# A change to a kernel

A Trainium2 kernel in raw Bass. Each change is traced through the code before it is run; then its result is given, and at the end why.

## The inputs

From the reference program:

~~~python
kernel_name = 'mk_seq_postln_d2_jaxref_r4_341c7e'
~~~

The reference program's inputs, by name, type and shape:

~~~text
L0_attn_x: float32 [4, 512, 512]
L0_attn_qk_w: float32 [512, 512]
L0_attn_vg_w: float32 [1024, 512]
L0_attn_o_w: float32 [512, 512]
L0_attn_a_w: float32 [16, 512]
L0_attn_b_w: float32 [16, 512]
L0_attn_b_bias: float32 [16]
L0_attn_beta_bias: float32 [16]
L0_attn_A_log: float32 [16]
L0_attn_dt_bias: float32 [16]
L0_attn_q_conv_w: float32 [256, 1, 4]
L0_attn_k_conv_w: float32 [256, 1, 4]
L0_attn_v_conv_w: float32 [512, 1, 4]
L0_ffn_gate_weight: float32 [8, 512]
L0_ffn_gate_up_weights: float32 [8, 704, 512]
L0_ffn_down_weights: float32 [8, 512, 352]
L0_ffn_shared_gate_up: float32 [1408, 512]
L0_ffn_shared_down: float32 [512, 704]
L1_attn_in_proj_w: float32 [2048, 512]
L1_attn_conv_w: float32 [1024, 4]
L1_attn_conv_b: float32 [1024]
L1_attn_x_proj_w: float32 [160, 1024]
L1_attn_dt_proj_w: float32 [1024, 128]
L1_attn_dt_proj_b: float32 [1024]
L1_attn_A_log: float32 [1024, 16]
L1_attn_D: float32 [1024]
L1_attn_out_proj_w: float32 [512, 1024]
L1_ffn_W_up: float32 [2048, 512]
L1_ffn_W_gate: float32 [2048, 512]
L1_ffn_W_down: float32 [512, 2048]
~~~

## The kernel

This version passes the check below. Parts that the changes do not touch are left out, as marked.

~~~python
from contextlib import ExitStack
import numpy as np
import concourse.bass as bass
from concourse import mybir
F32 = mybir.dt.float32
F32R = mybir.dt.float32r
BF16 = mybir.dt.bfloat16
U32 = mybir.dt.uint32
ALU = mybir.AluOpType
ACT = mybir.ActivationFunctionType
AX_X = mybir.AxisListType.X
ds = bass.ds
P = 128
B, T, D = 4, 512, 512
KT = D // P
NTOK = B * T
H, DK, DV = 16, 16, 32
CH = 16
NCH = T // CH
HG = 2
TL = HG * B
SCALE = DK ** -0.5
NQKV = 8
NPROJ = 12
E, FE = 8, 352
# ... lines 26 to 29 left out
BLK = 2 * P
NBLK = (2 * NTOK - E) // BLK + E
NH = 2 * NBLK
# ... lines 33 to 46 left out
    def link(self, ins):
        self.n += 1
        ins.then_inc(self.sem, 1)
        self.eng.wait_ge(self.sem, self.base + self.n)
def build(nc, a, out):
    ctx = ExitStack()
    with ctx:
# ... lines 54 to 94 left out
        KQ = view(0, 8192, "p (s l t) -> p s l t", s=2, l=TL)
        QT = view(8192, 4096, "p (l t) -> p l t", l=TL)
        LT = view(12288, 4096, "p (l t) -> p l t", l=TL)
        LTB = view(16384, 4096, "p (l t) -> p l t", l=TL)
        O = view(12288, 8192, "p (g h t) -> p g h t", g=HG, h=8)
        MT = view(20480, 4096, "p (l t) -> p l t", l=TL)
        AT = view(24576, 4096, "p (l t) -> p l t", l=TL)
        xin = view(20480, 8192, "p (k t) -> p k t", k=KT)
        V = view(28672, 8192, "p (l c v) -> p l c v", l=TL, c=NCH)
        V16 = view(28672, 8192, "p (g n v) -> p g n v", g=HG, n=B * NCH)
        wproj = view(28672, 6144, "p (c k m) -> p c k m", c=NPROJ, k=KT)
        vtok = view(28672 + 6144, 2048, "p (t c) -> p t c", t=KT)
        EX = 36864
        acc = view(EX, 1024, "p (s t) -> p s t", s=2)
        qks = view(EX + 1024, 2048, "p (c t) -> p c t", c=4)
        sq = view(EX + 3072, 2048, "p (c t) -> p c t", c=4)
        gst = view(EX + 5120, 2048, "p (c t) -> p c t", c=4)
        vst = view(EX + 7168, 2048, "p (c t) -> p c t", c=4)
        rows = view(EX + 9216, 1024, "p (s t) -> p s t", s=2)
# ... lines 114 to 122 left out
        tmpA = sb("tmpA", [P, 4, 512])
        dec = sb("dec", [P, 4, TL * NCH])
        bcol, nbg, gC, dcol = (dec[:, i].rearrange("p (l c) -> p l c", l=TL) for i in range(4))
        tA = tmpA[:].rearrange("p a t -> p (a t)")
        S = tA[:, 0:512].rearrange("p (s l v) -> p s l v", s=2, l=TL)
        R = tA[:, 512:1024].rearrange("p (s l v) -> p s l v", s=2, l=TL)
        Vn = tA[:, 1024:1536].rearrange("p (s l v) -> p s l v", s=2, l=TL)
        kst = tA[:, 1536:1792].rearrange("p (g m) -> p g m", g=HG)
# ... lines 131 to 137 left out
        selk = const(2 * 32).rearrange("p (c h) -> p c h", c=2)
        selkT = const(2 * P).rearrange("p (c m) -> p c m", c=2)
        bones = const(P)
        delta = const(T)
# ... lines 142 to 145 left out
        convw = const(NQKV * 4).rearrange("p (c j) -> p c j", c=NQKV)
        hp = const(4)
# ... lines 148 to 152 left out
        epsc = sb("epsc", [P, 4])
# ... lines 154 to 158 left out
        negA = sb("negA", [H, 1])
        bb = sb("bb", [48, 1])
        wab2 = sb("wab2", [P, KT, 48])
        psum = ctx.enter_context(nc.psum_tensor("psum", [P, 8, 512], F32))
        g_scr = scratch("g_scr", (B, P, 4 * T))
        v_tok = scratch("v_tok", (B, T, H * DV))
        w_exp = scratch("w_exp", (E, P, WGU))
        x_scr = scratch("x_scr", (NBLK * BLK, D))
        o_scr = scratch("o_scr", (NBLK * BLK, D))
        o_fm = scratch("o_fm", (B, H * DV, T))
        m_scr = scratch("m_scr", (P, TL * T))
        t_scr = scratch("t_scr", (P, TL * T))
        names = """consts xload wload conv_mm first_ok conv_ok qs_ok g_mm g_free g_out vt_out ab_mm gt_mm gt_a gt_d
        gt_row sq_ok nrm_mm std_ok rinv_ok bc_mm bc_used ab_used dch ach pch ini kx_ok g1_mm g_ev m_out
        m_in t_out t_in v_in pt_ok kx2_ok qx_ok tx_ok ax_ok kt_mm kdx_ok ks_mm r_ok tr_mm vn_ok st_mm
        s_ok o_mm o_ok osq_ok ostd_ok og_ok ms_mm kst_ok kst_mm xl_in on2 orv y_mm x_ok zr_out rl_out mk_ok sc_out gt_in0 gt_in1 ln_mean ln_c
# ... lines 175 to 187 left out
        for new, old, at in (
                ("xt_mm", "conv_mm", NQKV * B), ("xt_ok", "first_ok", NQKV * B), ("rk_mm", "gt_mm", B), ("sl_ok", "gt_row", B),
                ("rk_ini", "sq_ok", B), ("sh_mm", "nrm_mm", B), ("sx_ok", "std_ok", B), ("wh_ok", "rinv_ok", B),
                ("wl_ok", "bc_mm", 4 * B), ("bx_mm", "g_mm", 8 * B), ("bxh_ok", "ab_mm", 2 * B), ("bxl_ok", "gt_a", 2 * B),
                ("bg_mm", "gt_d", 2 * B), ("bu_mm", "qs_ok", NQKV * B), ("bs_ok", "kx_ok", NCH), ("ba_ok", "kx2_ok", NCH),
# ... lines 193 to 197 left out
                ("tg_in3", "o_out0", 16), ("td_in0", "o_out1", 16), ("td_in1", "o_out2", 16), ("oo_out0", "g_out", 64), ("oo_out1", "vt_out", 64)):
            renew(new, old, at)
        lnsq = tmpA[:]
# ... lines 201 to 227 left out
        both = view(46336, 128, "p (t e) -> p t e", t=NT)
# ... lines 229 to 233 left out
        jota = view(47008, NBLK)
        c_of, nb_of, cb_of, st_of, ones8 = (view(47032 + E * i, E) for i in range(5))
        eidf = view(47072, NBLK)
        slot_i = r_ix[:].rearrange("p t e -> p (t e)")
        eid_i = sb("eid_i", [P, NBLK], U32)
# ... lines 239 to 250 left out
        spe = tmpA[:].rearrange("p c t -> p (c t)")
# ... lines 252 to 283 left out
        def root_act(act, q):
            act.wait_ge(s["ln_var"], q + 1)
            nc.scalar.activation(lnstd, psum[:, 7], ACT.Sqrt, bias=epsc[:, 1:2]).then_inc(s["ln_std"], 1)
# ... lines 287 to 289 left out
        def center_dve(dve, q):
            v = nc.vector
            xb = x[:, :, (q % B) * T:(q % B + 1) * T]
            dve.wait_ge(s["ln_mean"], q + 1)
            v.tensor_tensor(xb, xb, psum[:, 7].unsqueeze(1).broadcast_to([P, KT, T]), ALU.subtract).then_inc(s["ln_c"], 1)
# ... lines 295 to 297 left out
        def root_inverse_dve(dve, q):
            dve.wait_ge(s["ln_std"], q + 1)
            nc.vector.reciprocal(lnrs, lnstd).then_inc(s["ln_c2"], 1)
        def apply_scale_dve(dve, q):
            xb = x[:, :, (q % B) * T:(q % B + 1) * T]
            dve.wait_ge(s["ln_c2"], q + 1)
            nc.vector.tensor_tensor(xb, xb, lnrs.unsqueeze(1).broadcast_to([P, KT, T]), ALU.mult).then_inc(s["ln_done"], 1)
# ... lines 305 to 307 left out
        def mean_pe(pe, q):
            mm = nc.tensor.matmul
            pe.wait_ge(s["x_ok"], q + 1)
            xb = x[:, :, (q % B) * T:(q % B + 1) * T]
            for k in range(KT):
                ins = mm(psum[:, 7], onesd[:], xb[:, k], start=(k == 0), stop=(k == KT - 1))
# ... lines 314 to 321 left out
        def prepare_sync(sp, part):
            if part < 3:
                for k in range(8 * part, min(8 * part + 8, NBLK)):
                    sp.dma_start(x_scr[BLK * k:BLK * k + BLK].rearrange("(p r) c -> p r c", p=P),
                                 LT[:, 3].unsqueeze(1).broadcast_to([P, 2, D])).then_inc(s["zr_out"], 16)
# ... lines 327 to 336 left out
        def moe_sync(sp):
            def shared(n):
                i, u, back = n % SC, n % 4, 4 if n < NA else 2
                if n in (NA, NA + 1):
                    wait(sp, "bd_mm", 2 * (NBLK - 1))
# ... lines 342 to 377 left out
            for k in range(NBLK):
                if k + 2 < NBLK:
# ... lines 380 to 385 left out
            store(NBLK - 1)
# ... lines 387 to 400 left out
        UN = 4 * NS
# ... lines 402 to 416 left out
        def scan_sync(sp):
# ... lines 418 to 429 left out
            def fill_bc(k):
                if k >= RING:
                    sp.wait_ge(s["hc_ok"], k - RING + 1)
                rows = bc_scr[k // UN].rearrange("(w n) t -> n w t", w=2)[unit(k % UN)[1]]
                sp.dma_start(BC[:, k % RING], rows.partition_broadcast(P)).then_inc(bc_in[k % RING][0], 16)
# ... lines 435 to 478 left out
        def route_consts_pool(pool):
# ... lines 480 to 487 left out
            g.iota(jota, [[1, NBLK]], base=0, channel_multiplier=0, allow_small_or_imprecise_dtypes=True).then_inc(s["rk_ini"], 1)
        def moe_pool(pool):
# ... lines 490 to 497 left out
            wait(pool, "oo_out0", 16 * ((NBLK + 1) // 2))
            wait(pool, "oo_out1", 16 * (NBLK // 2))
# ... lines 500 to 506 left out
            def add_rows(b):
                for t in range(4):
                    i = 4 * b + t
                    wait(pool, "cm_a", 2 * i + 2)
                    nc.gpsimd.tensor_tensor(ytk[:, t], ytk[:, t], G[b][:, t, 1], ALU.add).then_inc(s["cm_ok"], 1)
# ... lines 512 to 543 left out
        def route_exp(act, b):
            act.wait_ge(s["rt_d"], b + 1)
            nc.scalar.activation(r_e, r_e, ACT.Exp).then_inc(s["rt_a"], 1)
        def moe_act(act):
# ... lines 548 to 558 left out
            def round_x(b):
                if b == 2:
                    wait(act, "bd_mm", 2 * (NBLK - 1))
                if b == 3:
                    wait(act, "wl_ok", 4 * NBLK)
# ... lines 564 to 598 left out
            def scale_rows(i):
# ... lines 600 to 603 left out
                for w, o in ((0, ytk[:, t]), (1, G[b][:, t, 1])):
                    nc.scalar.activation(o, G[b][:, t, w], ACT.Identity, scale=wtop[:, w, i:i + 1]).then_inc(s["cm_a"], 1)
# ... lines 606 to 620 left out
            for h in range(NH):
# ... lines 622 to 625 left out
                if nx < NBLK:
# ... lines 627 to 631 left out
                if nx < NBLK:
# ... lines 633 to 649 left out
        def scan_act(act):
            act.sem_inc(s["dt_ok"], 2)
            ch = Chain(act, s["ach2"])
            ch.link(nc.scalar.activation(negA2[:], malog.rearrange("p c n -> p (c n)"), ACT.Exp))
            ch.link(nc.scalar.mul(negA2[:], negA2[:], -1.0))
            ch.link(nc.scalar.mul(dtb2[:], mamc[:, :, 5], 2.0))
            def first_tap(b, c):
# ... lines 657 to 661 left out
                nc.scalar.activation(cacc[:, c % 2], psum[:, 4 + c % 2], ACT.Identity, scale=mamc[:, c, 3:4],
                                     bias=mamc[:, c, 4:5]).then_inc(s["c_first"], 1)
# ... lines 664 to 676 left out
            def dt_in(b, c0):
                for c in (c0, c0 + 1):
# ... lines 679 to 681 left out
                    nc.scalar.activation(dt[:, b % 2, c], psum[:, 4 + c % 2], ACT.Identity, bias=dtb2[:, c:c + 1]).then_inc(s["dt_ok"], 1)
            def exp_half(b, h):
# ... lines 684 to 686 left out
                ch.link(nc.scalar.activation(spe, dt[:, b % 2, 4 * h:4 * h + 4].rearrange("p c t -> p (c t)"), ACT.Abs))
                nc.scalar.activation(spe, spe, ACT.Exp, scale=-1.0).then_inc(s["sp_a"], 1)
            def log_half(b, h):
                act.wait_ge(s["sp_d"], 2 * b + h + 1)
                nc.scalar.activation(spu, spu, ACT.Ln).then_inc(s["sp_a"], 1)
            def decays(b, i):
# ... lines 693 to 695 left out
                for t in range(2):
# ... lines 697 to 699 left out
                    nc.scalar.activation(psum[:, 2 + t], dt[:, b % 2, j + t], ACT.Exp, scale=negA2[:, at:at + 1]).then_inc(s["da_ok"], 1)
# ... lines 701 to 763 left out
        def weight_sums_act(act):
# ... lines 765 to 774 left out
            for j in range(12):
                act.wait_ge(s[f"ab_in{j % 3}"], 16 * (j // 3 + 1))
                nc.scalar.activation(absw[j % 3], absw[j % 3], ACT.Abs, accum_out=tsc[:, j:j + 1]).then_inc(s["ab_ok"], 1)
# ... lines 778 to 780 left out
        def ternary_act(act):
            act.sem_inc(s["t_s"], 1)
            act.sem_inc(s["t_up"], 1)
            def silu(n):
                act.wait_ge(s["t_act"], n + 1)
                act.wait_ge(s["t_g"], n + 1)
                nc.scalar.activation(ts[:, n % 2], psum[:, GT_BANK[n % 2]], ACT.Silu, scale=tsc[:, 15:16]).then_inc(s["t_s"], 1)
            def up(n):
                act.wait_ge(s["t_u"], n + 1)
                nc.scalar.activation(tu[:, n % 2], psum[:, 5], ACT.Identity, scale=tsc[:, 16:17]).then_inc(s["t_up"], 1)
# ... lines 791 to 825 left out
            for i in range(2):
                half = slice(256 * i, 256 * i + 256)
                act.wait_ge(s["ln_var"], q + 1 + i)
                nc.scalar.activation(lnstd[:, half], psum[:, 7 - i, 0:256], ACT.Sqrt, bias=epsc[:, 1:2]).then_inc(s["ln_std"], 1)
        def route_dve(dve, b, ch):
# ... lines 831 to 837 left out
            v.tensor_tensor(r_e, r_top, r_top[:, :, 0:1].broadcast_to([P, 4, E]), ALU.subtract).then_inc(s["rt_d"], 1)
# ... lines 839 to 842 left out
            v.tensor_tensor(both[:, tb], hot[:, 0, tb], hot[:, 1, tb], ALU.add).then_inc(s["mk_ok"], 1)
            dve.wait_ge(s["rt_a"], b + 1)
            ch.link(v.tensor_reduce(r_sum, r_e, AX_X, ALU.add))
            ch.link(v.reciprocal(wtop[:, 0, tb], r_sum))
            ch.link(v.tensor_tensor(wtop[:, 1, tb], r_e[:, :, 1], wtop[:, 0, tb], ALU.mult))
        def slots_dve(dve, ch):
# ... lines 849 to 857 left out
            ch.link(v.tensor_tensor_scan(cum.rearrange(flat), rmask.rearrange(flat), tot, 0.0, ALU.mult, ALU.add))
# ... lines 859 to 862 left out
            ch.link(v.tensor_reduce(nb_of, up, AX_X, ALU.add))
            ch.link(v.tensor_tensor_scan(cb_of, ones8, nb_of, 0.0, ALU.mult, ALU.add))
            ch.link(v.tensor_tensor(st_of, cb_of, nb_of, ALU.subtract))
            ch.link(v.tensor_tensor(cum, cum, tot_e, ALU.subtract))
            ch.link(v.scalar_tensor_tensor(out=cum, in0=st_of.unsqueeze(2).broadcast_to([P, E, NT]), scalar=float(BLK), in1=cum,
                                           op0=ALU.mult, op1=ALU.add))
            ch.link(v.tensor_tensor(tot_t, in_tile, cum.rearrange("p e t -> p t e"), ALU.add))
# ... lines 870 to 872 left out
            ch.link(v.tensor_reduce(slotf.rearrange("p (i t) -> p i t", i=2), own, AX_X, ALU.add))
            v.tensor_copy(slot_i, slotf).then_inc(s["sl_ok"], 1)
            past = rt[:, 0:NBLK * E].rearrange("p (j e) -> p j e", j=NBLK)
            ch.link(v.tensor_tensor(past, jota.unsqueeze(2).broadcast_to([P, NBLK, E]),
                                    cb_of.unsqueeze(1).broadcast_to([P, NBLK, E]), ALU.is_ge))
            ch.link(v.tensor_reduce(eidf, past, AX_X, ALU.add))
            ch.link(v.tensor_scalar(eidf, eidf, float(E - 1), None, ALU.min))
            v.tensor_copy(eid_i[:], eidf).then_inc(s["sl_ok"], 1)
        def residual_only(dve, q):
            xb = x[:, :, (q % B) * T:(q % B + 1) * T]
            dve.wait_ge(s["y_mm"], q + 1)
            nc.vector.tensor_tensor(xb, xb, psum[:, 0:4], ALU.add).then_inc(s["x_ok"], 1)
        def moe_dve(dve, ch):
            v = nc.vector
            def split_gu(n):
# ... lines 888 to 893 left out
                v.tensor_tensor(gul[pair(n)], gu[slot(n)], guh[pair(n)].bitcast(F32), ALU.subtract).then_inc(s["f_gs"], 1)
            def split_dn(n):
# ... lines 896 to 901 left out
                v.tensor_tensor(dnl[pair(n)], dn[slot(n)], dnh[pair(n)].bitcast(F32), ALU.subtract).then_inc(s["f_ds"], 1)
# ... lines 903 to 908 left out
            def rest(n):
# ... lines 910 to 912 left out
                v.tensor_tensor(hal[pair(n)], ha[pair(n)], hah[pair(n)].bitcast(F32), ALU.subtract).then_inc(s["f_hl"], 1)
            def rest_x(b):
                dve.wait_ge(s["xh_ok"], b + 1)
                v.tensor_tensor(xl[b], x[:, :, b * T:(b + 1) * T], xh[b].bitcast(F32), ALU.subtract).then_inc(s["xl_ok"], 1)
            def add_shared(b):
                xb = x[:, :, b * T:(b + 1) * T]
# ... lines 919 to 921 left out
                v.tensor_tensor(xb, xb, psum[:, 0:4], ALU.add).then_inc(s["sx_ok" if b < B - 1 else "x_ok"], 1)
            def lo(k, j):
# ... lines 924 to 926 left out
                v.tensor_tensor(wlo[u][0:p, c0:c1], wraw[u][0:p, c0:c1], whi[u][0:p, c0:c1].bitcast(F32),
                                ALU.subtract).then_inc(s["wl_ok"], 1)
            def tokens_lo(h):
# ... lines 930 to 932 left out
                v.tensor_tensor(xbl[:, h % 2].rearrange("p k t -> p (k t)"), psum[:, 6],
                                xbh[:, h % 2].rearrange("p k t -> p (k t)").bitcast(F32), ALU.subtract).then_inc(s["bxl_ok"], 1)
            def act_lo(h):
# ... lines 936 to 938 left out
                v.tensor_tensor(atl[:, h % 2], psum[:, 7, 0:384], ath[:, h % 2].bitcast(F32), ALU.subtract).then_inc(s["bal_ok"], 1)
# ... lines 940 to 945 left out
            def add_routed(i):
# ... lines 947 to 952 left out
                v.tensor_tensor(xt, xt, psum[:, 6].rearrange("p (k m) -> p k m", k=KT), ALU.add).then_inc(s["x_ok"] if last else s["cx_ok"], 1)
# ... lines 954 to 973 left out
            for h in range(NH):
# ... lines 975 to 980 left out
                if nx < NBLK:
# ... lines 982 to 1008 left out
        def residual_dve(dve, q):
            xb = x[:, :, (q % B) * T:(q % B + 1) * T]
            dve.wait_ge(s["y_mm"], q + 1)
            nc.vector.tensor_tensor(xb, xb, psum[:, 0:4], ALU.add).then_inc(s["x_ok"], 1)
            dve.wait_ge(s["x_ok"], q + 1)
            ln_dve(dve, q)
        def residual_tile(dve, b, m):
            xb = x[:, m, b * T:(b + 1) * T]
# ... lines 1017 to 1021 left out
            nc.vector.tensor_tensor(xb, xb, psum[:, bank], ALU.add).then_inc(s["res_ok" if m < 3 else "x_ok"], 1)
        def scan_dve(dve):
# ... lines 1024 to 1027 left out
            def conv(b, c):
                dve.wait_ge(s["c_first"], NDT * b + c + 1)
                o, ps = cacc[:, c % 2], psum[:, 4 + c % 2]
                for j in (1, 2, 3):
                    ins = v.scalar_tensor_tensor(out=o[:, j:], in0=ps[:, 0:T - j], scalar=mamc[:, c, 3 - j:4 - j],
                                                 in1=o[:, j:], op0=ALU.mult, op1=ALU.add)
# ... lines 1034 to 1036 left out
            def log1p_parts(b, h):
                dve.wait_ge(s["sp_a"], 4 * b + 2 * h + 1)
                ch.link(v.tensor_scalar(spu, spe, 1.0, None, ALU.add))
                v.scalar_tensor_tensor(out=spe, in0=spu, scalar=-1.0, in1=spe, op0=ALU.add, op1=ALU.subtract).then_inc(s["sp_d"], 1)
            def softplus(b, h):
# ... lines 1042 to 1044 left out
                ch.link(v.tensor_tensor(spu, spu, spe, ALU.subtract))
                v.scalar_tensor_tensor(out=d, in0=d, scalar=0.0, in1=spu, op0=ALU.max, op1=ALU.add).then_inc(s["sp_f"], 1)
# ... lines 1047 to 1051 left out
            def scan(b, i):
                k = UN * b + i
                dve.wait_ge(s["db_ok"], k + 1)
                for t in range(2):
                    dve.wait_ge(s["da_ok"], 2 * k + t + 1)
                    v.tensor_tensor_scan(dB[:, k % 4, t], psum[:, 2 + t], dB[:, k % 4, t], 0.0, ALU.mult, ALU.add).then_inc(s["sc"], 1)
# ... lines 1058 to 1064 left out
            def gate(b, c):
                xc, yc = xs[:, b % 2, c], dt[:, b % 2, c]
                dve.wait_ge(s["ys_ok"], NDT * b + c + 1)
                v.scalar_tensor_tensor(out=yc, in0=xc, scalar=mamd[:, c:c + 1], in1=yc, op0=ALU.mult,
                                       op1=ALU.add).then_inc(s["y_ok"], 1)
# ... lines 1070 to 1117 left out
        def scales_dve(dve, ch):
# ... lines 1119 to 1121 left out
            ch.link(v.tensor_reduce(mean, psum[:, 7, 0:12].rearrange("p (w h) -> p w h", h=4), AX_X, ALU.add))
            ch.link(v.tensor_scalar(mean, mean, D / (F1 * D), EPS_T, ALU.mult, ALU.add))
# ... lines 1124 to 1126 left out
        def ternary_dve(dve):
            v = nc.vector
            ch = Chain(dve, s["dch3"])
            def quantise(w, h):
# ... lines 1131 to 1137 left out
                v.scalar_tensor_tensor(out=q, in0=m, scalar=tsc[:, 21 + w:22 + w], in1=tg, op0=ALU.is_lt, op1=ALU.subtract
# ... lines 1139 to 1142 left out
            def rest(n):
                u = n % 4
                dve.wait_ge(s["th_ok"], n + 1)
                v.tensor_tensor(tal[u], ta[:, u % 2], tah[u].bitcast(F32), ALU.subtract).then_inc(s["tl_ok"], 1)
            def rest_x(b, i):
                k = slice(2 * i, 2 * i + 2)
                dve.wait_ge(s["xh_ok"], B + 2 * b + i + 1)
                v.tensor_tensor(txl[:, k], x[:, k, b * T:(b + 1) * T], txh[:, k].bitcast(F32), ALU.subtract).then_inc(s["xl_ok"], 1)
            def residual(b):
                q = 3 * B + b
                xb = x[:, :, b * T:(b + 1) * T]
                dve.wait_ge(s["y_mm"], q + 1)
                v.scalar_tensor_tensor(out=xb, in0=psum[:, 0:4], scalar=tsc[:, 17:18], in1=xb, op0=ALU.mult,
                                       op1=ALU.add).then_inc(s["x_ok"], 1)
# ... lines 1157 to 1192 left out
            for m in range(KT):
                xb = x[:, m, q % B * T:q % B * T + T]
                dve.wait_ge(s["y_mm"], 4 * B + m)
                v.scalar_tensor_tensor(out=xb, in0=psum[:, m], scalar=tsc[:, 17:18], in1=xb, op0=ALU.mult,
                                       op1=ALU.add).then_inc(s["x_ok"], 1)
            for i in range(2):
                xb = x[:, :, q % B * T + 256 * i:q % B * T + 256 * i + 256]
                dve.wait_ge(s["ln_mean"], q + 1 + i)
                v.tensor_tensor(xb, xb, psum[:, 7 - i, 0:256].unsqueeze(1).broadcast_to([P, KT, 256]), ALU.subtract).then_inc(s["ln_c"], 1)
            for i in range(2):
                xb, half = x[:, :, q % B * T + 256 * i:q % B * T + 256 * i + 256], slice(256 * i, 256 * i + 256)
                dve.wait_ge(s["ln_std"], q + 1 + i)
                v.reciprocal(lnrs[:, half], lnstd[:, half]).then_inc(s["ln_c2"], 1)
                dve.wait_ge(s["ln_c2"], q + 1 + i)
                v.tensor_tensor(xb, xb, lnrs[:, half].unsqueeze(1).broadcast_to([P, KT, 256]), ALU.mult).then_inc(s["ln_done"], 1)
# ... lines 1208 to 1603 left out
        def _(sp):
# ... lines 1605 to 1607 left out
            for b in range(B):
                sp.dma_start(xin[:, :, b * T:(b + 1) * T], a["x"][:, :, b * T:(b + 1) * T]).then_inc(s["xload"], 16)
            sp.wait_ge(s["ini"], 5)
            for b in range(B):
                prepare_sync(sp, b)
                sp.wait_ge(s["g_free"], 2 + 8 * b + 4)
                sp.dma_start(g_scr[b], gst.rearrange("p c t -> p (c t)")).then_inc(s["g_out"], 16)
# ... lines 1615 to 1617 left out
            for hg in range(HG):
                for h in range(8):
                    c = (hg * 8 + h) * DV
                    sp.dma_start(V16[16 * h:16 * h + 16, hg],
# ... lines 1622 to 1646 left out
        def _(pool):
            ch = Chain(pool, s["pch"])
            nc.gpsimd.memset(epsc[:, 0:1], EPS_L2).then_inc(s["ini"], 1)
            nc.gpsimd.memset(epsc[:, 1:2], EPS_LN).then_inc(s["ini"], 1)
            nc.gpsimd.memset(epsc[:, 2:3], EPS_RMS).then_inc(s["ini"], 1)
            nc.gpsimd.memset(onesd[:], 1.0 / D).then_inc(s["ini"], 1)
            nc.gpsimd.memset(LT[:, 3], 0.0).then_inc(s["ini"], 1)
            nc.gpsimd.memset(wab2[:, :, 16:32], 0.0).then_inc(s["ini"], 1)
            pool.wait_ge(s["consts"], 16)
            for w in range(2):
                nc.gpsimd.tensor_copy(wab2[:, :, 32 * w:32 * w + H], wab[:, :, H * w:H * w + H]).then_inc(s["ini"], 1)
            pool.wait_ge(s["bc_used"], 4 + 4 * B)
            pool.wait_ge(s["qs_ok"], NQKV * B)
            pool.wait_ge(s["g_out"], 16 * B)
            pool.wait_ge(s["vt_out"], 16 * B)
            def expand(dst, src, i, done):
                nc.gpsimd.tensor_tensor(dst.rearrange("p l (h j) -> p l h j", h=8),
                                        src[:, :, ds(i * CH, CH)].unsqueeze(2).broadcast_to([P, TL, 8, CH]),
                                        bmask.unsqueeze(1).unsqueeze(3).broadcast_to([P, TL, 8, CH]),
                                        ALU.mult).then_inc(done, 1)
            with pool.Fori(0, NCH // 2) as half:
                for u in range(2):
                    c = 2 * half
                    pool.wait_ge(s["g1_mm"], c + u + 1)
                    expand(KX[:, u], KQ[:, 0], c + u, s["kx_ok"])
            pool.wait_ge(s["g1_mm"], 2 + NCH)
            pool.wait_ge(s["ab_ok"], 12)
            with pool.Fori(0, NCH // 2) as half:
                for u in range(2):
                    c = 2 * half
                    pool.wait_ge(s["kt_mm"], c + u + 1)
                    pool.wait_ge(s["r_ok"], c + u + 2)
                    expand(KX[:, u], KQ[:, 0], c + u, s["kx2_ok"])
                    pool.wait_ge(s["o_mm"], c + u + 1)
                    expand(QX[:, u], QT, c + u, s["qx_ok"])
            for b in range(B):
                u = b % 2
                pool.wait_ge(s[f"ol_in{u}"], 32 * (b // 2 + 1))
                if b == 1:
                    route_consts_pool(pool)
                nc.gpsimd.tensor_tensor(gl[:, u], gl[:, u], ot[:, u], ALU.mult).then_inc(s["og_ok"], 1)
            moe_pool(pool)
            scan_pool(pool)
            ternary_pool(pool)
        @block.scalar
        def _(act):
            ch = Chain(act, s["ach"])
            act.wait_ge(s["ini"], 4)
            act.sem_inc(s["o_ok"], 2)
            act.wait_ge(s["consts"], 16)
            act.sem_inc(s["g_free"], 2)
# ... lines 1698 to 1705 stand in the diff
                        if c >= 2 or b:
                            act.wait_ge(s["qs_ok"], NQKV * b + c - 1)
                        nc.scalar.activation(acc[:, c % 2], psum[:, 4 + c % 4], ACT.Identity,
                                             scale=convw[:, c, 3:4]).then_inc(s["first_ok"], 1)
                    if c:
                        if c == 1 and b:
                            act.wait_ge(s["bc_used"], 4 + 4 * b)
                        act.wait_ge(s["conv_ok"], 2 + NQKV * b + c)
                        dst = qks[:, c - 1] if c <= 4 else vst[:, c - 5]
# ... lines 1715 to 1741 stand in the diff
                if b:
                    act.wait_ge(s["vt_out"], 16 * b)
                for i in range(4):
                    act.wait_ge(s["g_mm"], 8 * b + 4 + i + 1)
                    nc.scalar.copy(vtok[:, :, i * P:(i + 1) * P],
                                   psum[:, 4 + i].rearrange("p (t c) -> p t c", t=4)).then_inc(s["g_free"], 1)
            weight_sums_act(act)
            with act.Fori(0, NCH // 2) as half:
                for u in range(2):
                    c = 2 * half
                    act.wait_ge(s["ks_mm"], c + u + 1)
                    nc.scalar.copy(kst, psum[:, u, 0:HG * P].rearrange("p (g m) -> p g m", g=HG)).then_inc(s["kst_ok"], 1)
                    act.wait_ge(s["tr_mm"], c + u + 1)
                    nc.scalar.copy(Vn[:, u], psum[:, 6, 256:512].rearrange("p (l v) -> p l v", l=TL)).then_inc(s["vn_ok"], 1)
                    act.wait_ge(s["o_mm"], 2 + c + u + 1)
                    nc.scalar.copy(O[:, :, :, ds((c + u) * CH, CH)],
                                   psum[:, 2:4, 0:P].rearrange("p g (h i) -> p g h i", h=8)).then_inc(s["o_ok"], 1)
            def o_square(b):
                act.wait_ge(s[f"ol_in{b % 2}"], 32 * (b // 2 + 1))
                if b:
                    act.wait_ge(s["ms_mm"], 4 * b)
                nc.scalar.activation(osq, ot[:, b % 2], ACT.Square).then_inc(s["osq_ok"], 1)
            def o_root(b):
                if b:
                    act.wait_ge(s["on2"], 4 * b)
                for j in range(4):
                    act.wait_ge(s["ms_mm"], 4 * b + j + 1)
                    nc.scalar.activation(ostd[:, j], psum[:, 4 + j % 2], ACT.Sqrt, bias=epsc[:, 2:3]).then_inc(s["ostd_ok"], 1)
            o_square(0)
            o_root(0)
            for b in range(B):
                if b + 1 < B:
                    o_square(b + 1)
                    o_root(b + 1)
                if b:
                    route_exp(act, b - 1)
                square_act(act, b)
                root_act(act, b)
            route_exp(act, B - 1)
            moe_act(act)
            scan_act(act)
            ternary_act(act)
        @block.vector
# ... lines 1785 to 1791 stand in the diff
            dve.sem_inc(s["bc_used"], 4)
            dve.sem_inc(s["ab_used"], 2)
# ... lines 1794 to 1801 stand in the diff
                    for j in (1, 2, 3):
                        ins = v.scalar_tensor_tensor(out=o[:, j:], in0=ps[:, 0:T - j], scalar=convw[:, c, 3 - j:4 - j],
                                                     in1=o[:, j:], op0=ALU.mult, op1=ALU.add)
# ... lines 1805 to 1853 stand in the diff
                    c = 2 * half
                    dve.wait_ge(s["g1_mm"], 2 + c + u + 1)
                    g = psum[:, u, 0:256].rearrange("p (l i) -> p l i", l=TL)
                    v.tensor_tensor(MT[:, :, ds((c + u) * CH, CH)], g[:, :, 0:CH], LTB[:, :, ds((c + u) * CH, CH)], ALU.mult)
                    v.tensor_tensor(AT[:, :, ds((c + u) * CH, CH)], g[:, :, CH:2 * CH], LT[:, :, ds((c + u) * CH, CH)],
                                    ALU.mult).then_inc(s["g_ev"], 1)
            dve.wait_ge(s["v_in"], 256)
            ch.link(v.tensor_tensor(V, V, bcol.unsqueeze(3).broadcast_to([P, TL, NCH, DV]), ALU.mult))
            dve.wait_ge(s["g_out"], 16 * B)
            dve.wait_ge(s["vt_out"], 16 * B)
            ch.link(v.tensor_copy(PT, dl16.unsqueeze(2).broadcast_to([P, CH, 2 * TL, CH])))
            dve.wait_ge(s["m_in"], 256)
            for i in range(1, CH):
                t = ptmp[:, 0:2 * TL * i * i].rearrange("p (l j m) -> p l j m", l=2 * TL, j=i)
                ch.link(v.tensor_tensor(t, PT[:, 0:i, :, 0:i].rearrange("p j l m -> p l j m"),
                                        PM[:, 0:i, :, i].rearrange("p m l -> p l m").unsqueeze(2).broadcast_to([P, 2 * TL, i, i]),
                                        ALU.mult))
                ch.link(v.tensor_reduce(PT[:, 0:i, :, i].rearrange("p j l -> p l j"), t, AX_X, ALU.add, negate=True))
            dve.sem_inc(s["pt_ok"], 1)
            dve.wait_ge(s["t_in"], 16)
            dve.wait_ge(s["ab_ok"], 12)
            def expand(dst, src, i, done):
                v.tensor_tensor(dst.rearrange("p l (h j) -> p l h j", h=8),
                                src[:, :, ds(i * CH, CH)].unsqueeze(2).broadcast_to([P, TL, 8, CH]),
                                bmask.unsqueeze(1).unsqueeze(3).broadcast_to([P, TL, 8, CH]), ALU.mult).then_inc(done, 1)
            v.memset(S[:, 0], 0.0).then_inc(s["s_ok"], 1)
            with dve.Fori(0, NCH // 2) as half:
                for u in range(2):
                    c = 2 * half
                    i = c + u
                    dve.wait_ge(s["s_ok"], i + 1)
                    v.tensor_tensor(S[:, 1 - u], S[:, u], gC[:, :, ds(i, 1)].broadcast_to([P, TL, DV]), ALU.mult).then_inc(s["dvx"], 1)
# ... lines 1886 to 1891 left out
                    v.tensor_tensor(R[:, u], R[:, u], V[:, :, ds(i, 1), :].rearrange("p l o v -> p l (o v)"), ALU.add).then_inc(s["r_ok"], 1)
# ... lines 1893 to 1898 left out
                    v.tensor_tensor(S[:, 1 - u], S[:, 1 - u], psum[:, 7, 0:256].rearrange("p (l v) -> p l v", l=TL),
                                    ALU.add).then_inc(s["s_ok"], 1)
            def gated(b):
                dve.wait_ge(s["og_ok"], b + 1)
                for j in range(4):
                    dve.wait_ge(s["ostd_ok"], 4 * b + j + 1)
                    v.reciprocal(ostd[:, j], ostd[:, j]).then_inc(s["orv"], 1)
                    dve.wait_ge(s["orv"], 4 * b + j + 1)
                    v.tensor_tensor(ot[:, b % 2, j], ostd[:, j], gl[:, b % 2, j], ALU.mult).then_inc(s["on2"], 1)
            scales_dve(dve, ch)
            gated(0)
            for b in range(B):
                if b + 1 < B:
                    gated(b + 1)
                if b == 0:
                    dve.wait_ge(s["xl_in"], 32)
                residual_only(dve, b)
                if b:
                    route_dve(dve, b - 1, ch)
                center_dve(dve, b)
                scale_dve(dve, b)
            route_dve(dve, B - 1, ch)
            moe_dve(dve, ch)
            scan_dve(dve)
            ternary_dve(dve)
        @block.tensor
        def _(pe):
            mm = nc.tensor.matmul
            pe.wait_ge(s["consts"], 16)
            pe.wait_ge(s["wload"], 48)
            pe.sem_inc(s["g1_mm"], 2)
            pe.sem_inc(s["o_mm"], 2)
            pe.sem_inc(s["kt_mm"], 2)
            pe.sem_inc(s["cw_used"], 2)
            pe.sem_inc(s["red_mm"], 4)
            pe.sem_inc(s["t_dn"], 4)
            for b in range(B):
                pe.wait_ge(s["xload"], 64)
                xb = xin[:, :, b * T:(b + 1) * T]
                def proj(c, bank, done):
# ... lines 1939 to 1951 stand in the diff
                    elif j >= 4:
                        pe.wait_ge(s["conv_ok"], 2 + NQKV * b + j - 4 + 1)
                    elif b:
                        pe.wait_ge(s["g_free"], 2 + 8 * b - 4 + j + 1)
                def gate_tile(i):
                    ring_wait(NQKV + i)
                    proj(NQKV + i, 4 + i, s["g_mm"])
                def values_t(i):
                    ring_wait(NQKV + 4 + i)
                    pe.wait_ge(s["qs_ok"], NQKV * b + 4 + i + 1)
                    for t in range(KT):
                        ins = nc.tensor.transpose(psum[:, 4 + i, t * P:(t + 1) * P], vst[:, i, t * P:(t + 1) * P], ident)
                    ins.then_inc(s["g_mm"], 1)
                def inverse_norms(i):
# ... lines 1966 to 2000 stand in the diff
                    mm(psum[:, bank], pace_l, pace_r, start=True, stop=True)
            pe.wait_ge(s["ab_used"], 2 + 2 * B)
            pace(2, 16)
            with pe.Fori(0, NCH // 2) as half:
                for u in range(2):
                    c = 2 * half
                    pe.wait_ge(s["kx_ok"], c + u + 1)
                    pe.wait_ge(s["g_ev"], c + u + 1)
                    for l in range(TL):
                        if l in (2, 4, 6):
                            pace(2, 1)
                        ins = mm(psum[:, u, l * 32:(l + 1) * 32], KX[:, u, l], KQ[:, :, l, ds((c + u) * CH, CH)], start=True, stop=True)
                    ins.then_inc(s["g1_mm"], 1)
            with pe.Fori(0, NCH // 2) as half:
                for u in range(2):
                    c = 2 * half
                    i = c + u
                    pe.wait_ge(s["kx2_ok"], i + 1)
                    pe.wait_ge(s["s_ok"], i + 1)
                    for l in range(TL):
                        q = DV * (l % B)
                        ins = mm(psum[q:q + DV, u, l // B * P:(l // B + 1) * P], S[:, u, l], KX[:, u, l], start=True, stop=True)
                    ins.then_inc(s["ks_mm"], 1)
                    def keys_t(ls):
                        for l in ls:
                            ins = nc.tensor.transpose(psum[:, 4 + l // 4, (l % 4) * P:(l % 4 + 1) * P], KX[:, u, l], ident)
                        return ins
                    pe.wait_ge(s["kdx_ok"], i + 1)
                    keys_t(range(4))
                    pe.wait_ge(s["kst_ok"], i + 1)
                    for g in range(HG):
                        ins = nc.tensor.transpose(psum[:, 6, g * P:(g + 1) * P], kst[:, g], ident)
                    ins.then_inc(s["kst_mm"], 1)
                    keys_t(range(4, TL)).then_inc(s["kt_mm"], 1)
                    pace(u, 3)
                    pe.wait_ge(s["r_ok"], 2 + i + 1)
# ... lines 2037 to 2088 left out
def kernel(**inp):
# ... lines 2090 to 2102 left out
    selk = np.zeros((P, 2, 32), f)
    selkT = np.zeros((P, 2, P), f)
    for c in range(2):
        for h in range(8):
            selk[16 * h:16 * h + 16, c, 8 * c + h] = 1
            for r in (0, 32):
                selkT[r + 8 * c + h, c, 16 * h:16 * h + 16] = 1
    delta = (p[:, None] % CH == tok[None] % CH).astype(f)
# ... lines 2111 to 2116 left out
    convw = conv.reshape(NQKV, P, 4).transpose(1, 0, 2)
    hp = np.zeros((P, 4), f)
    for i, n in enumerate(("L0_attn_dt_bias", "L0_attn_b_bias", "L0_attn_beta_bias", "L0_attn_A_log")):
        hp[:H, i] = g[n]
# ... lines 2121 to 2124 left out
    cst = np.concatenate([flat(np.ascontiguousarray(v)) for v in (
        np.eye(P, dtype=f), selk, selkT, bones, delta, smask, bmask, dl16, iota8, convw, hp,
# ... lines 2127 to 2146 left out
    def gate_up(gt, upw, n):
        t = np.stack([gt.reshape(n, P, KT, P), upw.reshape(n, P, KT, P)])
# ... lines 2149 to 2176 left out
~~~

## The check

Each version is built for the chip and then run in the instruction-level simulator with its race detector on. The run must end, and the outputs must be finite and agree with the reference within bounds. A version can fail by a data race, a semaphore race, a deadlock, NaN or inf, wrong values, a read of memory that it has not written, or a refusal by the build. The simulator fills memory that was never written with NaN and refuses most reads of bytes that still belong to an earlier tile.

## Change 1, to the kernel above

~~~diff
--- before.py
+++ after.py
@@ -1698,8 +1698,20 @@
             ch.link(nc.scalar.activation(small[0:H, 0:1], hp[0:H, 3:4], ACT.Exp))
             ch.link(nc.scalar.mul(negA[:], small[0:H, 0:1], -1.0))
             ch.link(nc.scalar.activation(bb[32:48], hp[0:H, 1:2], ACT.Identity, bias=hp[0:H, 2:3]))
-            gt = [gst[0:H, i] for i in range(4)]
+            gt = [sq[0:H, i] for i in range(4)]
             for b in range(B):
+                act.wait_ge(s["gt_mm"], b + 1)
+                if b:
+                    act.wait_ge(s["nrm_mm"], b)
+                    act.wait_ge(s["ab_mm"], 2 * b)
+                ch.link(nc.scalar.activation(rows[32:48, 1], psum[32:48, 0], ACT.Sigmoid, bias=bb[32:48]))
+                ch.link(nc.scalar.activation(gt[0], psum[0:H, 0], ACT.Identity, bias=hp[0:H, 0:1]))
+                ch.link(nc.scalar.activation(gt[1], gt[0], ACT.Abs))
+                nc.scalar.activation(gt[1], gt[1], ACT.Exp, scale=-1.0).then_inc(s["gt_a"], 1)
+                act.wait_ge(s["gt_d"], 2 * b + 1)
+                nc.scalar.activation(gt[3], gt[2], ACT.Ln).then_inc(s["gt_a"], 1)
+                act.wait_ge(s["gt_d"], 2 * b + 2)
+                nc.scalar.activation(rows[0:H, 0], gt[0], ACT.Exp, scale=negA[:]).then_inc(s["gt_row"], 1)
                 for c in range(NQKV + 1):
                     if c < NQKV:
                         act.wait_ge(s["conv_mm"], NQKV * b + c + 1)
@@ -1715,27 +1727,14 @@
                         nc.scalar.activation(dst, acc[:, (c - 1) % 2], ACT.Silu).then_inc(s["qs_ok"], 1)
                     if c == 4:
                         act.wait_ge(s["qs_ok"], NQKV * b + 4)
+                        act.wait_ge(s["gt_row"], b + 1)
                         nc.scalar.activation(sq, qks, ACT.Square).then_inc(s["sq_ok"], 1)
-                        act.wait_ge(s["gt_mm"], b + 1)
-                        if b:
-                            act.wait_ge(s["g_out"], 16 * b)
-                            act.wait_ge(s["ab_mm"], 2 * b)
-                        ch.link(nc.scalar.activation(rows[32:48, 1], psum[32:48, 2], ACT.Sigmoid, bias=bb[32:48]))
-                        ch.link(nc.scalar.activation(gt[0], psum[0:H, 2], ACT.Identity, bias=hp[0:H, 0:1]))
-                        ch.link(nc.scalar.activation(gt[1], gt[0], ACT.Abs))
-                        nc.scalar.activation(gt[1], gt[1], ACT.Exp, scale=-1.0).then_inc(s["gt_a"], 1)
-                    if c == 5:
-                        act.wait_ge(s["gt_d"], 2 * b + 1)
-                        nc.scalar.activation(gt[3], gt[2], ACT.Ln).then_inc(s["gt_a"], 1)
-                    if c == 6:
+                    if c == 7:
                         act.wait_ge(s["nrm_mm"], b + 1)
-                        if b:
-                            act.wait_ge(s["ab_used"], 2 + 2 * b)
-                        nc.scalar.activation(tmpA[0:64, 3], psum[0:64, 0], ACT.Sqrt, bias=epsc[0:64, 0:1]).then_inc(s["std_ok"], 1)
-                    if c == 7:
-                        act.wait_ge(s["gt_d"], 2 * b + 2)
-                        nc.scalar.activation(rows[0:H, 0], gt[0], ACT.Exp, scale=negA[:]).then_inc(s["gt_row"], 1)
-                act.wait_ge(s["gt_row"], b + 1)
+                        act.wait_ge(s["ab_used"], 2 + 2 * (b + 1))
+                        nc.scalar.activation(tmpA[0:64, 0], psum[0:64, 2], ACT.Sqrt, bias=epsc[0:64, 0:1]).then_inc(s["std_ok"], 1)
+                if b:
+                    act.wait_ge(s["g_out"], 16 * b)
                 for i in range(4):
                     act.wait_ge(s["g_mm"], 8 * b + i + 1)
                     nc.scalar.activation(gst[:, i], psum[:, 4 + i], ACT.Silu).then_inc(s["g_free"], 1)
@@ -1785,7 +1784,7 @@
         def _(dve):
             ch = Chain(dve, s["dch"])
             v = nc.vector
-            gt = [gst[0:H, i] for i in range(4)]
+            gt = [sq[0:H, i] for i in range(4)]
             dve.wait_ge(s["consts"], 16)
             dve.sem_inc(s["conv_ok"], 2)
             dve.sem_inc(s["tl_ok"], 2)
@@ -1794,8 +1793,9 @@
             dve.sem_inc(s["g_ev"], 2)
             dve.sem_inc(s["kdx_ok"], 1)
             dve.sem_inc(s["r_ok"], 2)
+            c3 = "p (c i) -> p c i"
             for b in range(B):
-                for c in range(NQKV):
+                def conv_tile(c):
                     dve.wait_ge(s["first_ok"], NQKV * b + c + 1)
                     o = acc[:, c % 2]
                     ps = psum[:, 4 + c % 4]
@@ -1805,49 +1805,60 @@
                         if j < 3:
                             ch.link(ins)
                     ins.then_inc(s["conv_ok"], 1)
-                    if c == 5:
-                        dve.wait_ge(s["gt_a"], 2 * b + 1)
-                        v.tensor_scalar(gt[2], gt[1], 1.0, None, ALU.add).then_inc(s["gt_d"], 1)
-                        dve.wait_ge(s["gt_d"], 2 * b + 1)
-                        ch.link(v.scalar_tensor_tensor(out=gt[1], in0=gt[2], scalar=-1.0, in1=gt[1], op0=ALU.add, op1=ALU.subtract))
-                        ch.link(v.tensor_scalar(rows[32:48, 1], rows[32:48, 1], 2.0, None, ALU.mult))
-                    if c == 6:
-                        dve.wait_ge(s["gt_a"], 2 * b + 2)
-                        ch.link(v.tensor_tensor(gt[3], gt[3], gt[1], ALU.subtract))
-                        v.scalar_tensor_tensor(out=gt[0], in0=gt[0], scalar=0.0, in1=gt[3], op0=ALU.max,
-                                               op1=ALU.add).then_inc(s["gt_d"], 1)
-                    if c == 7:
-                        dve.wait_ge(s["std_ok"], b + 1)
-                        v.reciprocal(tmpA[0:64, 2], tmpA[0:64, 3]).then_inc(s["rinv_ok"], 1)
-                for i in range(4):
-                    dve.wait_ge(s["bc_mm"], 4 * b + i + 1)
-                    dst = KQ[:, 1 - i // 2, (i % 2) * B + b]
-                    v.scalar_tensor_tensor(out=dst, in0=qks[:, i], scalar=SCALE if i < 2 else 1.0,
-                                           in1=psum[:, (i + 1) % 2], op0=ALU.mult, op1=ALU.mult).then_inc(s["bc_used"], 1)
-                dve.wait_ge(s["bc_used"], 4 + 4 * (b + 1))
-                if b == 3:
-                    dve.wait_ge(s["zr_out"], 16 * NBLK)
-                for hg in range(HG):
-                    l = hg * B + b
+                def decay_scans(hg):
+                    l, pa = hg * B + b, psum[:, 2 - 2 * hg]
+                    a0, a1, gm = tmpA[:, 0], tmpA[:, 1], tmpA[:, 2 + hg]
+                    if b == 3 and hg == 0:
+                        dve.wait_ge(s["zr_out"], 16 * NBLK)
                     dve.wait_ge(s["ab_mm"], 2 * b + hg + 1)
-                    pa, pb = psum[:, 2], psum[:, 3]
-                    a0, a1, gm, t3 = (tmpA[:, i] for i in range(4))
                     ch.link(v.tensor_tensor(a0, pa, smask, ALU.mult))
                     ch.link(v.tensor_tensor(a1, pa, a0, ALU.subtract))
                     ch.link(v.tensor_tensor_scan(LT[:, l], a0, delta, 0.0, ALU.mult, ALU.add))
                     ch.link(v.tensor_tensor_scan(gm, a0, a1, 0.0, ALU.mult, ALU.add))
-                    ch.link(v.tensor_tensor(QT[:, l], KQ[:, 1, l], gm, ALU.mult))
+                    ch.link(v.tensor_tensor(LTB[:, l], LT[:, l], delta, ALU.subtract))
+                def decay_columns(hg):
+                    l, pb = hg * B + b, psum[:, 3 - 2 * hg]
+                    t3, gm = tmpA[:, 1], tmpA[:, 2 + hg]
                     ch.link(v.tensor_tensor(t3, gm, delta, ALU.mult))
-                    c3 = "p (c i) -> p c i"
                     ch.link(v.tensor_reduce(nbg[:, l], t3.rearrange(c3, i=CH), AX_X, ALU.add))
                     ch.link(v.tensor_tensor(t3, pb, delta, ALU.mult))
                     ch.link(v.tensor_reduce(bcol[:, l], t3.rearrange(c3, i=CH), AX_X, ALU.add))
                     ch.link(v.scalar_tensor_tensor(out=nbg[:, l], in0=nbg[:, l], scalar=-1.0, in1=bcol[:, l],
                                                    op0=ALU.mult, op1=ALU.mult))
-                    ch.link(v.tensor_tensor(LTB[:, l], LT[:, l], delta, ALU.subtract))
                     ch.link(v.tensor_copy(gC[:, l], gm.rearrange(c3, i=CH)[:, :, CH - 1]))
                     ch.link(v.tensor_copy(dcol[:, l], LT[:, l].rearrange(c3, i=CH)[:, :, CH - 1]))
                     v.tensor_tensor(LTB[:, l], LTB[:, l], pb, ALU.mult).then_inc(s["ab_used"], 1)
+                dve.wait_ge(s["gt_a"], 2 * b + 1)
+                v.tensor_scalar(gt[2], gt[1], 1.0, None, ALU.add).then_inc(s["gt_d"], 1)
+                dve.wait_ge(s["gt_d"], 2 * b + 1)
+                ch.link(v.scalar_tensor_tensor(out=gt[1], in0=gt[2], scalar=-1.0, in1=gt[1], op0=ALU.add, op1=ALU.subtract))
+                ch.link(v.tensor_scalar(rows[32:48, 1], rows[32:48, 1], 2.0, None, ALU.mult))
+                dve.wait_ge(s["gt_a"], 2 * b + 2)
+                ch.link(v.tensor_tensor(gt[3], gt[3], gt[1], ALU.subtract))
+                v.scalar_tensor_tensor(out=gt[0], in0=gt[0], scalar=0.0, in1=gt[3], op0=ALU.max,
+                                       op1=ALU.add).then_inc(s["gt_d"], 1)
+                conv_tile(0)
+                conv_tile(1)
+                decay_scans(0)
+                conv_tile(2)
+                decay_columns(0)
+                conv_tile(3)
+                conv_tile(4)
+                decay_scans(1)
+                conv_tile(5)
+                decay_columns(1)
+                conv_tile(6)
+                dve.wait_ge(s["std_ok"], b + 1)
+                v.reciprocal(tmpA[0:64, 1], tmpA[0:64, 0]).then_inc(s["rinv_ok"], 1)
+                conv_tile(7)
+                for i in range(4):
+                    dve.wait_ge(s["bc_mm"], 4 * b + i + 1)
+                    dst = KQ[:, 1 - i // 2, (i % 2) * B + b]
+                    v.scalar_tensor_tensor(out=dst, in0=qks[:, i], scalar=SCALE if i < 2 else 1.0,
+                                           in1=psum[:, 3 - i % 2], op0=ALU.mult, op1=ALU.mult).then_inc(s["bc_used"], 1)
+                dve.wait_ge(s["bc_used"], 4 + 4 * (b + 1))
+                for hg in range(HG):
+                    ch.link(v.tensor_tensor(QT[:, hg * B + b], KQ[:, 1, hg * B + b], tmpA[:, 2 + hg], ALU.mult))
             dve.wait_ge(s["ab_used"], 2 + 2 * B)
             with dve.Fori(0, NCH // 2) as half:
                 for u in range(2):
@@ -1939,13 +1950,20 @@
                     for k in range(KT):
                         ins = mm(psum[:, bank], wproj[:, c, k], xb[:, k], start=(k == 0), stop=(k == KT - 1))
                     ins.then_inc(done, 1)
+                def gate_rows(b):
+                    xb = xin[:, :, b * T:(b + 1) * T]
+                    pe.wait_ge(s["ini"], 8)
+                    if b:
+                        pe.wait_ge(s["ab_used"], 2 + 2 * b)
+                    for k in range(KT):
+                        ins = mm(psum[0:48, 0], wab2[:, k], xb[:, k], start=(k == 0), stop=(k == KT - 1))
+                    ins.then_inc(s["gt_mm"], 1)
                 def spread(hg):
+                    pe.wait_ge(s["gt_row"], b + 1)
                     if hg == 0:
-                        pe.wait_ge(s["gt_row"], b + 1)
-                    else:
-                        pe.wait_ge(s["ab_used"], 2 + 2 * b + 1)
-                    mm(psum[:, 2], selkT[0:H, hg], rows[0:H, 0], start=True, stop=True)
-                    mm(psum[:, 3], selkT[32:48, hg], rows[32:48, 1], start=True, stop=True).then_inc(s["ab_mm"], 1)
+                        pe.wait_ge(s["bc_used"], 4 + 4 * b)
+                    mm(psum[:, 2 - 2 * hg], selkT[0:H, hg], rows[0:H, 0], start=True, stop=True)
+                    mm(psum[:, 3 - 2 * hg], selkT[32:48, hg], rows[32:48, 1], start=True, stop=True).then_inc(s["ab_mm"], 1)
                 def ring_wait(j):
                     if j >= 12:
                         pe.wait_ge(s["g_free"], 2 + 8 * b + j - 12 + 1)
@@ -1966,35 +1984,35 @@
                     if i >= 2:
                         pe.wait_ge(s["bc_used"], 4 + 4 * b + i - 1)
                     r = 32 * (i // 2)
-                    mm(psum[:, (i + 1) % 2], selkT[r:r + 32, i % 2], tmpA[r:r + 32, 2], start=True, stop=True).then_inc(s["bc_mm"], 1)
+                    mm(psum[:, 3 - i % 2], selkT[r:r + 32, i % 2], tmpA[r:r + 32, 1], start=True, stop=True).then_inc(s["bc_mm"], 1)
+                if b == 0:
+                    gate_rows(0)
                 for c in range(NQKV):
                     ring_wait(c)
                     proj(c, 4 + c % 4, s["conv_mm"])
-                    if c == 3:
-                        pe.wait_ge(s["ini"], 8)
-                        pe.wait_ge(s["ab_used"], 2 + 2 * b)
-                        for k in range(KT):
-                            ins = mm(psum[0:48, 2], wab2[:, k], xb[:, k], start=(k == 0), stop=(k == KT - 1))
-                        ins.then_inc(s["gt_mm"], 1)
+                    if c in (2, 3):
+                        spread(c - 2)
                     if c == 6:
                         pe.wait_ge(s["sq_ok"], b + 1)
-                        pe.wait_ge(s["bc_used"], 4 + 4 * b)
+                        pe.wait_ge(s["ab_used"], 2 + 2 * b + 1)
                         for i in range(4):
-                            ins = mm(psum[32 * (i // 2):32 * (i // 2) + 32, 0], selk[:, i % 2], sq[:, i], start=(i % 2 == 0), stop=(i % 2 == 1))
+                            ins = mm(psum[32 * (i // 2):32 * (i // 2) + 32, 2], selk[:, i % 2], sq[:, i], start=(i % 2 == 0), stop=(i % 2 == 1))
                         ins.then_inc(s["nrm_mm"], 1)
                 gate_tile(0)
                 gate_tile(1)
+                if b + 1 < B:
+                    gate_rows(b + 1)
+                gate_tile(2)
+                gate_tile(3)
                 pe.wait_ge(s["rinv_ok"], b + 1)
                 inverse_norms(0)
                 inverse_norms(1)
-                gate_tile(2)
+                values_t(0)
+                values_t(1)
                 inverse_norms(2)
                 inverse_norms(3)
-                spread(0)
-                gate_tile(3)
-                for i in range(4):
-                    values_t(i)
-                spread(1)
+                values_t(2)
+                values_t(3)
             pace_l, pace_r = ident.bitcast(BF16)[:, 0:P], delta.bitcast(BF16)[:, 0:T]
             def pace(bank, n):
                 for _ in range(n):
~~~

### Trace

**Step 1, hunks in order.**
- ACT preamble: `gt` moves from `gst[0:H, i]` to `sq[0:H, i]`. The decay-gate block moves ahead of the conv loop and reads PSUM bank 0 instead of 2. It waits `gt_mm`, then `nrm_mm` b and `ab_mm` 2b.
- ACT loop: `Square` gains a `gt_row` wait. The Sqrt moves to c == 7, bank 2 into `tmpA[0:64, 0]`, gated by `ab_used` 2+2(b+1). The `g_out` wait moves to before the gst Silus.
- DVE: `gt` is renamed likewise. The conv loop is unrolled into `conv_tile`, with `decay_scans` and `decay_columns` between tiles. Spread banks are 2/3 for hg 0 and 0/1 for hg 1; gm goes to `tmpA[:, 2+hg]`.
- DVE tail: the q/k scaling reads bank `3 - i % 2`, and `QT` is written last, after every `ab_used` increment.
- PE: `gate_rows` uses bank 0, `spread` runs at c = 2 and 3, norm sums use bank 2, `inverse_norms` use banks 3/2. Gate tiles, `gate_rows(b+1)` and value transposes are reordered.

**Step 2, `gt` in `sq`.** Do norm matmuls of trip b-1 still read `sq` when the gate block overwrites it? ACT waits `nrm_mm` ≥ b first (b=1: 1; b=3: 3), and DVE's `gt[2]` write follows `gt_a`. `Square` then overwrites gt after `gt_row` ≥ b+1, which follows `gt_d` 2b+2 and so DVE's last gt write. Rows 0 to H-1 of all four gt slices are written before they are read: 0 and 1 by ACT, 2 by DVE, 3 by ACT.

**Step 3, `rows`.** At b=1 ACT waits `ab_mm` ≥ 2, so both earlier spreads have read both rows. DVE's doubling of `rows[32:48, 1]` is linked before `gt_d` 2b+2, the final Exp follows that, and `spread` waits `gt_row` b+1. Ordered.

**Step 4, banks 0 and 1.** `gate_rows(b)` waits `ab_used` 2+2b, which covers DVE's reads of both banks in trip b-1 (`decay_columns(1)` comes last). `spread(1)` overwrites bank 0 after `gt_row`, itself after ACT's linked reads. For b=0, `wab2` is covered by `ini` 8: six memsets plus two copies make 8.

**Step 5, banks 2 and 3 within a trip.** `spread(0)` waits `bc_used` 4+4b, so all four scalings of b-1 are finished. Norm sums overwrite bank 2 after `ab_used` 2+2b+1, past `decay_columns(0)`, which also finishes bank 3. ACT's Sqrt reads bank 2 after `nrm_mm`. `inverse_norms(0)` writes bank 3 and `(1)` bank 2 after `rinv_ok`, which follows the Sqrt. `(2)` and `(3)` wait `bc_used` 4+4b+1 and 4+4b+2. These reuses are covered. The last scaling, i=3, reads bank 2, and its increment to 4+4(b+1) is not waited on inside the trip; the next `spread(0)` is the waiter for b < 3.

**Step 6, `tmpA`.** Sqrt writes slice 0 after all decay work (`ab_used` 2+2(b+1)); the reciprocal writes slice 1; PE reads slice 1. The next `decay_scans` comes after DVE has waited for `bc_mm` 4b+4, so PE has read it. Slices 2 and 3 are held for the `QT` products, which are linked before reuse.

**Step 7, cycles.** At b=0 PE does `gate_rows(0)` and projects tiles 0 to 2, then waits `gt_row` 1; ACT and DVE need only `gt_mm` 1 to produce it. `nrm_mm` needs `sq_ok` (ACT's c=4) and the first `ab_used`. ACT's c=7 needs both `ab_used`; DVE gives the second after tile 5, and tile 6's first tap precedes ACT's stop. DVE then waits `std_ok` before tile 7, whose first tap ACT already issued. `gate_rows(b+1)` waits the second `ab_used`, with no need for a later PE instruction. At b=3 `zr_out` comes from DMAs issued in SP parts 0 to 2. No cycle appears.

**Step 8, `QT` after `ab_used`.** Could GpSimd expand `QT` before DVE writes it? It waits `g1_mm` 2+NCH = 18. PE's last g1 matmuls need `g_ev` ≥ 16, preset 2, so 14 real DVE increments issued after the linked `QT` writes. The order holds through that path.

**Step 9, end of the last trip, bank 2.** After the b loop PE runs `pe.wait_ge(s["ab_used"], 2 + 2 * B)` and then `pace(2, 16)`, where each call is `mm(psum[:, bank], pace_l, pace_r, start=True, stop=True)`: sixteen writes over bank 2. Formerly bank 2 was used last by the spread, and the final `ab_used` was DVE's last read of it. Who reads bank 2 last now? DVE's scaling at b=3, i=3, with `in1=psum[:, 3 - i % 2]` = bank 2, counted by `bc_used`, reaching 4+16 = 20.

`ab_used` reaches 2+8 = 10 at `decay_columns(1)`, before `conv_tile(6)`, so PE's wait passes long before that read. PE's strongest wait on `bc_used` in the trip is in `inverse_norms(3)`: 4+12+2 = 18, which covers i=0 and 1 only.

**Step 10, another route for that order?** After `inverse_norms(3)` PE runs `values_t(2)` and `(3)`. Their waits are `g_free` 2+24+3 and +4 (ACT's gst Silus 2 and 3) and `qs_ok` 24+7 and +8 (ACT's Silus into `vst`). `qs_ok` 32 follows DVE's tile 7, before the scalings; the gst Silus wait on `g_mm` and `g_out`. None follows DVE's i=3 scaling. The pace matmuls read `ident` and `delta`, constants. GpSimd's `bc_used` 20 wait reaches PE only through `kx_ok`, after the pace.

TensorE and VectorE run independently. The Trainium skill's PSUM page says a TensorE write and a VectorE access of one bank × quadrant at the same time collide, and need a semaphore by bank. Here PE has just eight transposes to do while DVE works through i=2 and i=3 over 512 columns each, so overlap is also likely in time.

**Step 11, weighing.** The moved gate path, `tmpA`, `rows` and `QT` all close. One fault remains: the unchanged `ab_used` wait before `pace(2, 16)` no longer covers bank 2's last reader. It is unordered on every schedule, so the race detector is expected to report the PE write against the DVE read of bank 2 before any wrong output is compared.

Verdict before the run: it fails with a data race (chance of passing: 5 in 100).

### Result

The version failed with a data race.

~~~text
PsumBankConflict: PSUM bank conflict (core 0): DVE READ(psum) and the earlier PE WRITE(psum) both use PSUM bank 2, partitions 0-31, and nothing orders them: the earlier instruction is PE instruction #331 and engine DVE is only synchronized with PE instructions through #312.
Prior Instruction I-11841 :  PE Matmult out=[dt.float32@psum_set+1024:[[4096, 128], [1, 512]]] in=[dt.bfloat16@cst_set+1152:[[4504, 128], [1, 512]], dt.bfloat16@cst_set:[[4504, 128], [1, 128]]] start_tensor_calc=True stop_tensor_calc=True tile_size=(128, 128) tile_position=(0, 0) 
Current Instruction I-6895 : DVE TensorScalarPtr wait:S[bc_mm]>=16 out=[dt.float32@arena_set+3584:[[47104, 128], [1, 512]]] in=[dt.float32@arena_set+39424:[[47104, 128], [1, 512]], 1, dt.float32@psum_set+1024:[[4096, 128], [1, 512]]] op0=AluOpType.mult reverse0=False op1=AluOpType.mult reverse1=False apply_transpose=False is_tensor_scalar_addr=False is_scalar_tensor_tensor=True is_tensor_tensor_scan=False negate_second_output=False  update:S[bc_used]++1
~~~

## Trying a fix

Steps 9 and 10 found this: PE #331 is a pace matmul at `psum_set+1024`, bank 2. The DVE read waits `bc_mm>=16`, so it is the b=3, i=3 scaling. PE must wait for `bc_used` 20 before `pace(2, 16)`, as GpSimd already does.

~~~diff
--- before.py
+++ after.py
@@ -2019,4 +2019,5 @@
                     mm(psum[:, bank], pace_l, pace_r, start=True, stop=True)
             pe.wait_ge(s["ab_used"], 2 + 2 * B)
+            pe.wait_ge(s["bc_used"], 4 + 4 * B)
             pace(2, 16)
             with pe.Fori(0, NCH // 2) as half:
~~~

The count is the preset 4 plus 16 scalings, so 20 includes the last read of bank 2 and also the i=2 read of bank 3. DVE needs only `bc_mm` 16 to get there, and PE issues that matmul before the new wait, so no cycle arises. The kept `ab_used` wait covers banks 0 and 1. The remaining risk is a second fault behind the first, in left-out lines; the printed reuses appear ordered. Chance of passing: 88 in 100.

The patched version passed the check.

The run confirms that waiting for `bc_used` 20 before `pace(2, 16)` clears the conflict and lets the whole check pass; the patched version was not run on a chip. The patch cures the fault. It gives up only the overlap of the first pace matmuls with the last scalings. Another place to mend is the bank: `pace(0, 16)` would write a bank whose last reader the kept `ab_used` wait already covers; that version was not run.

## Why change 1 failed

The message gives the rule: a PE write and a DVE read in the same partitions of one PSUM bank need an order between them.

In the passing kernel the same wait and pace were safe. The scaling read banks 0 and 1, and it finished before the `ab_used` increments; the last bank 2 reads were linked before the final one.

On a chip (not run), the PSUM page says a TensorE write overlapping a VectorE read in one bank × quadrant raises `PSUM_COLLISION` and gives wrong data.

The trace in hindsight. The forecast was right, and steps 9 and 10 decided it by the true cause.

Step 8 is false in its counts. "2+NCH = 18" takes NCH as 16, but T // CH = 512 // 16 = 32, so the wait is 34. "`g_ev` ≥ 16, preset 2, so 14 real DVE increments" should read 32 and 30. The ordering conclusion survives.

Step 9 says "the final `ab_used` was DVE's last read of it" of bank 2. That instruction read `pb`, bank 3; bank 2's last read was the earlier linked `a1` subtract. The outcome is unaffected.

Step 5 says that the increment to 4+4(b+1) "is not waited on inside the trip". DVE itself waits for it there, at `dve.wait_ge(s["bc_used"], 4 + 4 * (b + 1))` before the `QT` products. The statement holds for PE, whose order decides the fault, so the outcome is again unaffected.

The patched version, whose only edit is the added wait, bears out the other closed doubts in the simulator.

To carry over. When a change moves a PSUM bank's last reader behind a different semaphore, recheck the unchanged waits of later writers of that bank, including dummy matmuls after the loop, to see that the last trip's read is still ordered before them.
